# A change to a kernel

A Trainium2 kernel in raw Bass. Each change is traced through the code before it is run; then its result is given, and at the end why.

## The inputs

From the reference program:

~~~python
kernel_name = 'mk_prb_d1_jaxref_r4_9857e3'
_drawn_inputs = setup_inputs
def setup_inputs(seed: int=0):
    np.random.seed(seed)
    _w = jnp.asarray
    def _L0_attn_setup():
        import jax, jax.numpy as jnp
        import numpy as np
        import math
        DIM, NHEAD, WINDOW = (256, 16, 128)
        DK = DIM // NHEAD
        key = jax.random.key(seed)
        k1, k2, k3 = jax.random.split(key, 3)
        x = jax.random.normal(k1, (4, 512, DIM), dtype=jnp.float32)
        w_qkv = jax.random.normal(k2, (3 * DIM, DIM), dtype=jnp.float32) * (1.0 / math.sqrt(DIM))
        w_proj = jax.random.normal(k3, (DIM, DIM), dtype=jnp.float32) * (1.0 / math.sqrt(DIM))
        return {'x': x, 'w_qkv': w_qkv, 'w_proj': w_proj}
    _L0_attn_in = _L0_attn_setup()
    def _L0_ffn_setup():
        import jax, jax.numpy as jnp
        import numpy as np
        B, S, H, I, E, K = (2, 128, 256, 128, 64, 8)
        key = jax.random.key(seed)
        ks = jax.random.split(key, 8)
        return {'hidden_states': jax.random.normal(ks[0], (B, S, H), dtype=jnp.float32), 'router_w': jax.random.normal(ks[1], (H, E), dtype=jnp.float32) * 0.02, 'shared_gate_w': jax.random.normal(ks[2], (H, I), dtype=jnp.float32) * 0.02, 'shared_up_w': jax.random.normal(ks[3], (H, I), dtype=jnp.float32) * 0.02, 'shared_down_w': jax.random.normal(ks[4], (I, H), dtype=jnp.float32) * 0.02, 'expert_gate_k': jax.random.normal(ks[5], (E, H, I), dtype=jnp.float32) * 0.02, 'expert_up_k': jax.random.normal(ks[6], (E, H, I), dtype=jnp.float32) * 0.02, 'expert_down_k': jax.random.normal(ks[7], (E, I, H), dtype=jnp.float32) * 0.02}
    _L0_ffn_in = _L0_ffn_setup()
    _d = {'L0_attn_x': _L0_attn_in['x'], 'L0_attn_w_qkv': _L0_attn_in['w_qkv'], 'L0_attn_w_proj': _L0_attn_in['w_proj'], 'L0_ffn_router_w': _L0_ffn_in['router_w'], 'L0_ffn_shared_gate_w': _L0_ffn_in['shared_gate_w'], 'L0_ffn_shared_up_w': _L0_ffn_in['shared_up_w'], 'L0_ffn_shared_down_w': _L0_ffn_in['shared_down_w'], 'L0_ffn_expert_gate_k': _L0_ffn_in['expert_gate_k'], 'L0_ffn_expert_up_k': _L0_ffn_in['expert_up_k'], 'L0_ffn_expert_down_k': _L0_ffn_in['expert_down_k']}
    _x0 = _d['L0_attn_x']
    _d['L0_attn_x'] = jax.random.normal(jax.random.fold_in(jax.random.key(seed), 1), (4, 1024, 256), dtype=_x0.dtype)
    del _x0
    return _d
def setup_inputs(seed=0):
    import zlib
    import numpy as np
    out = dict(_drawn_inputs(seed))
    spreads = {}
    factors = {'L0_ffn_router_w': 8.0,
     'L0_ffn_shared_gate_w': 4.846,
     'L0_ffn_shared_up_w': 4.784,
     'L0_ffn_shared_down_w': 4.809,
     'L0_ffn_expert_gate_k': 8.0,
     'L0_ffn_expert_up_k': 8.0,
     'L0_ffn_expert_down_k': 8.0}
    for name, (base, spread) in spreads.items():
        noise = np.random.default_rng([zlib.crc32(name.encode()), seed]).standard_normal(out[name].shape)
        drawn = base * np.exp(spread * noise) if base else spread * noise
        out[name] = jnp.asarray(drawn.astype(out[name].dtype))
    for name, factor in factors.items():
        out[name] = (out[name] * factor).astype(out[name].dtype)
    return out
~~~

## The kernel

This version passes the check below. Parts that the changes do not touch are left out, as marked.

~~~python
from contextlib import ExitStack
from itertools import count
import numpy as np
import concourse.bass as bass
from concourse import mybir
F32 = mybir.dt.float32
BF16 = mybir.dt.bfloat16
F16 = mybir.dt.float16
I32 = mybir.dt.int32
ALU = mybir.AluOpType
ACT = mybir.ActivationFunctionType
AX = mybir.AxisListType
P = 128
B, T, D = 4, 1024, 256
NTOK = B * T
# ... lines 16 to 18 left out
NE, K, I = 64, 8, 128
# ... lines 20 to 22 left out
CH = 512
NCH = NTOK // CH
# ... lines 25 to 34 left out
NB_ROUTED = (NTOK * K) // P + NE
W_COL = D
ROW = D + NE
WCOLS = 2 * 2 * I + D
XR = 16
WR = 16
WARM = 8
# ... lines 42 to 46 left out
VALUE = IOTA + NB_ROUTED
NCONST = VALUE + NTILE
LAG = 2
# ... lines 50 to 60 left out
def project(nc, ctx, x, w_qk, w_vr, w_exp, c_f32, keep):
# ... lines 62 to 64 left out
    before, ones_b = cb[:, P:2 * P], cb[:, 2 * P:3 * P]
    def sb(name, shape, dt=F32):
        return ctx.enter_context(nc.sbuf_tensor(name, shape, dt))
    def sem(name):
        return ctx.enter_context(nc.semaphore(name))
    parts = keep["wb"][:, 0:WARM * WCOLS].bitcast(BF16).rearrange("p (j o n t) -> p j o n t", j=2, o=4, n=NSPLIT)
    rows = sb("rows", [P, NROWS, TPC, ROW])
    wqk = sb("wqk", [P, 2, 2 * D])
    wvr = sb("wvr", [P, 2, D + NE])
# ... lines 74 to 76 left out
    both = sb("ex_and_affinities", [P, 2, 2, TPC, NE])
    ex, aff = both[:, 0, :, :, :], both[:, 1, :, :, :]
    two = sb("marked_and_weights", [P, 2, TPC, NE])
    marked, weights = two[:, 0, :, :], two[:, 1, :, :]
    best = sb("best", [P, TPC, K])
    rsum = sb("rsum", [P, 2, 2, TPC])
    XT, QK, VR, CNT = 0, 2, 5, 7
    totals = banks[CNT][:, TPC * NE:(TPC + 1) * NE]
    consts_in, weights_in = sem("consts_in"), sem("weights_in")
    x_in = [sem(f"x_in{c}") for c in range(NCH)]
    consts_ready = sem("consts_ready")
    dve_a, dve_b, dve_c = sem("dve_a"), sem("dve_b"), sem("dve_c")
    xn_ready, turned, xT_ready = sem("xn_ready"), sem("turned"), sem("xT_ready")
    qk_ready, hi_ready, rest_ready, mid_ready, lo_ready = (
        sem("qk_ready"), sem("hi_ready"), sem("rest_ready"), sem("mid_ready"), sem("lo_ready"))
    parts_out, rows_out, w_sh, shared_in = keep["parts_out"], keep["rows_out"], keep["w_sh"], keep["shared_in"]
    vr_ready, vr_free, ex_ready, aff_ready = sem("vr_ready"), sem("vr_free"), sem("ex_ready"), sem("aff_ready")
    chosen_ready, share_ready, count_ready, count_read = (
        sem("chosen_ready"), sem("share_ready"), sem("count_ready"), sem("count_read"))
    weights_ready, rows_ready = sem("weights_ready"), sem("rows_ready")
# ... lines 97 to 107 left out
    def sync(sp):
# ... lines 109 to 115 left out
        for c in range(1, NCH):
            load(c)
        sp.dma_start(w_sh[:, :], w_exp[NE, :, :]).then_inc(shared_in, 16)
        for c in range(NCH):
            for o in range(2 if c == NCH - 1 else 4):
# ... lines 121 to 125 left out
    def scalar(act):
# ... lines 127 to 129 left out
        def take_vr(c, t):
# ... lines 131 to 135 left out
            nc.scalar.activation(ex[:, c % 2, t, :], banks[VR + t % 2][:, D:D + NE], ACT.Exp, scale=-1.0
# ... lines 137 to 150 left out
        for c in range(NCH):
# ... lines 152 to 160 left out
            if c + 1 < NCH:
# ... lines 162 to 166 left out
        take_mid(NCH - 1, 3)
        for o in (2, 3):
            act.wait_ge(lo_ready, (NCH - 1) * 4 + o + 1)
            store_part(act, NCH - 1, o)
    def gpsimd(pool):
        for c in range(NCH):
# ... lines 173 to 181 left out
            nc.gpsimd.tensor_tensor(rows[:, c % NROWS, :, W_COL:W_COL + NE], weights[:, :, :],
                                    rsum[:, c % 2, 1, :].unsqueeze(2).to_broadcast([P, TPC, NE]),
                                    ALU.mult).then_inc(rows_ready, 1)
    def vector(dve):
        var, cho = Chain(dve, dve_a), Chain(dve, dve_b)
        def columns(c):
            first = 0 if c == 0 else (c - 1) % 2 * TPC
            return first, slice(0, TPC if c in (0, NCH - 1) else 2 * TPC)
# ... lines 190 to 210 left out
        def halve(c):
            _, w = columns(c)
            var.wait()
            var.done(nc.vector.tensor_scalar(small[:, 7, w].bitcast(I32), small[:, 3, w].bitcast(I32), 1, None,
                                             ALU.logical_shift_right))
        def guess(c):
            _, w = columns(c)
            var.wait()
            var.done(nc.vector.tensor_scalar(small[:, 6, w].bitcast(I32), small[:, 7, w].bitcast(I32), -1.0, MAGIC,
# ... lines 220 to 285 left out
        def count(c):
            dve.wait_ge(count_ready, c + 1)
            dve.wait_ge(dve_c, c + 1)
            nc.vector.tensor_tensor(slot[:, (c + 1) * TPC:(c + 2) * TPC, :],
                                    banks[CNT][:, 0:TPC * NE].rearrange("p (t e) -> p t e", t=TPC),
                                    base[:, c + 1:c + 2, :].to_broadcast([P, TPC, NE]), ALU.add)
            nc.vector.tensor_tensor(base[:, c + 2, :], base[:, c + 1, :], totals, ALU.add).then_inc(dve_c, 1)
            dve.sem_inc(count_read, 1)
# ... lines 294 to 299 left out
        nc.vector.tensor_copy(iota[:, :], consts[:, IOTA:IOTA + NB_ROUTED])
# ... lines 301 to 304 left out
        for c in range(NCH):
            if c > 0:
                leave(c - 1, 3)
            if c + 1 < NCH:
                normalise(c + 1)
            if c + 3 < NCH:
                moments(c + 3)
            n = c + 2
            if n % 2 and n < NCH:
# ... lines 314 to 354 left out
        leave(NCH - 1, 3)
        count(NCH - 1)
    def tensor(pe, ahead):
# ... lines 358 to 365 left out
        def count(c):
# ... lines 367 to 371 left out
            nc.tensor.matmul(banks[CNT][:, 0:TPC * NE], before, tiles(0, TPC), start=True, stop=False,
                             skip_group_check=True)
            for t in range(1, TPC):
                nc.tensor.matmul(banks[CNT][:, t * NE:TPC * NE], ones_b, tiles(0, TPC - t), start=False,
# ... lines 376 to 380 left out
        def values_affinities(c, t):
            reach(pe, vr_free, c * TPC + t - 1)
            for h in range(2):
                done = nc.tensor.matmul(banks[VR + t % 2][:, 0:D + NE],
# ... lines 385 to 398 left out
        for c in range(NCH):
# ... lines 400 to 406 left out
            if c + 1 < NCH:
# ... lines 408 to 411 left out
        count(NCH - 1)
# ... lines 413 to 416 left out
def load_weights(sp, keep, w_exp, e):
    place = e % WR
    sp.dma_start(keep["wb"][:, place * WCOLS:(place + 1) * WCOLS], w_exp[e, :, :]).then_inc(keep["w_in"][place], 16)
def fields(engine, table, n, at, most):
    regs = [engine.alloc_register(f"entry_{next(NUMBER)}") for k in range(n)]
    engine.load(regs, table[0:1, bass.ds(at, n)])
    return [bass.RuntimeValue.of_register_unchecked(reg, min_val=0, max_val=most) for reg in regs]
def unpack(words, k, most):
    word = words[k // PACK]
    return ((word >> (PACK_BITS * (k % PACK))) & ((1 << PACK_BITS) - 1)).with_bounds(min_val=0, max_val=most)
def expert_of(words, k):
    return unpack(words, k, NE - 1)
def place_of(words, k):
    word = words[k // PACK]
    return ((word >> (PACK_BITS * (k % PACK))) & (WR - 1)).with_bounds(min_val=0, max_val=WR - 1)
def route(nc, ctx, keep, w_exp, left):
    meta_d = keep["meta_d"]
    consts, chosen, base, slot, iota, xT_all = keep["routing"]
    meta, packed, idx8, slot_ids, banks = (keep[name] for name in ("meta", "packed", "idx8", "slot_ids", "banks"))
    ident, res, w_sh, ends_row = keep["ident"], keep["res"], keep["w_sh"], keep["ends_row"]
    def sb(name, shape, dt=F32):
        return ctx.enter_context(nc.sbuf_tensor(name, shape, dt))
    def sem(name):
        return ctx.enter_context(nc.semaphore(name))
    HB = 3
    hot_b = left["rows"].rearrange("p n t c -> p (n t c)").bitcast(F16).rearrange("p (n k b) -> p n k b", n=HB, k=K)
    hot_l = left["rest"].rearrange("p n t -> p (n t)").bitcast(F16).rearrange("p (n k l) -> p n k l", n=HB, k=K)
    hot_v = [tile.bitcast(F16).rearrange("p (k l) -> p k l", k=K) for tile in
             (consts[:, 0:K * P // 2], *(chosen.rearrange("p n e -> p (n e)")[:, h * K * P:(h + 1) * K * P]
                                         for h in range(2)))]
    gate = left["wqk"]
    aT = left["both"].rearrange("p a c t e -> p a (c t e)")
    place_i = left["two"].rearrange("p a t e -> p a (t e)").bitcast(I32)
    place_2 = keep["wp"].rearrange("p h c -> p (h c)").bitcast(F16).rearrange("p (a x two) -> p a x two", a=2, two=2)
    free = left["wvr"].rearrange("p h c -> p (h c)")
    top8 = free[:, 0:NTILE * K].rearrange("p (n k) -> p n k", k=K)
    blk = free[:, NTILE * K:NTILE * K + 4 * NE].rearrange("p (k e) -> p k e", e=NE)
    junk = free[:, NTILE * K + 4 * NE:NTILE * K + 5 * NE]
    blk_i = free[:, NTILE * K + 5 * NE:NTILE * K + 6 * NE].bitcast(I32)
    upper = slot_ids.bitcast(F32)
    cols = sb("cols", [P, MB])
    meta_c = sb("meta_c", [P, MB], I32)
    unused = sb("unused", [P, NB_ROUTED], F16)
    value = consts[:, VALUE:VALUE + NTILE]
    IDLE = NTOK // 2 // P
    dve_r, meta_ready, meta_out, meta_in = sem("dve_r"), sem("meta_ready"), sem("meta_out"), sem("meta_in")
    lanes_ready, lanes_scaled, blocks_ready, hot_used, tokens_ready, packed_ready = (
        sem("lanes_ready"), sem("lanes_scaled"), sem("blocks_ready"), sem("hot_used"), sem("tokens_ready"),
        sem("packed_ready"))
    parts_out, rows_out, shared_in = (keep[name] for name in ("parts_out", "rows_out", "shared_in"))
    unused_ready = sem("unused_ready")
    rows_stored, gu_ready, gate_ready, act_ready, x_put, y_ready, y_taken, tick = (
        sem("rows_stored"), sem("gu_ready_s"), sem("gate_ready_s"), sem("act_ready_s"),
        sem("x_put"), sem("y_ready_s"), sem("y_taken_s"), sem("route_tick"))
    rest_ready, vr_free, count_read, lo_ready, rows_ready, counted = (
        left[name] for name in ("rest_ready", "vr_free", "count_read", "lo_ready", "rows_ready", "counted"))
    G, NUMS, U, Y = 0, 2, 4, 6
    def sync(sp):
        for j in range(2):
            sp.wait_ge(parts_out[j], 16 * 16 * (NCH // 2))
        for j in range(NROWS):
            sp.wait_ge(rows_out[j], 16 * len(range(j, NCH, NROWS)))
        sp.sem_inc(rows_stored, 1)
        for e in range(WARM):
            load_weights(sp, keep, w_exp, e)
        sp.wait_ge(meta_ready, 1)
        sp.dma_start(meta_d.rearrange("o (c p) -> p (o c)", p=P), meta_c[:, :],
                     allow_slow_non_contiguous=True).then_inc(meta_out, 16)
        sp.wait_ge(meta_out, 16)
        sp.dma_start(meta[:, :], meta_d).then_inc(meta_in, 16)
    def vector(dve):
        chain = Chain(dve, dve_r)
        dve.wait_ge(counted, NCH + 1)
        def product(c):
            dve.wait_ge(gate_ready, c + 1)
            if c > 1:
                dve.wait_ge(y_ready, (c - 1) * 2)
            nc.vector.tensor_tensor(aT[:, c % 2, :], gate[:, c % 2, :], banks[U + c % 2], ALU.mult
                                    ).then_inc(act_ready, 1)
        chain.done(nc.vector.tensor_scalar(blk_i[:, :], base[:, NCH + 1, :], float(P - 1), None, ALU.add))
        chain.wait()
        chain.done(nc.vector.tensor_scalar(blk_i[:, :], blk_i[:, :], 7, None, ALU.logical_shift_right))
        chain.wait()
        nblk, ends, some, one = (blk[:, k, :] for k in range(4))
        starts = nblk
        chain.done(nc.vector.tensor_copy(nblk, blk_i[:, :]))
        chain.done(nc.vector.memset(one, 1.0))
        chain.wait()
        chain.done(nc.vector.tensor_tensor_scan(ends, one, nblk, 0.0, ALU.mult, ALU.add))
        chain.done(nc.vector.tensor_scalar(some, nblk, 0.0, None, ALU.is_gt))
        chain.wait()
        chain.done(nc.vector.tensor_tensor(starts, ends, nblk, ALU.subtract))
        chain.wait()
        chain.done(nc.vector.tensor_scalar(starts, starts, float(P), 1.0, ALU.mult, ALU.add))
        chain.wait()
        mine = slot[:, TPC:, :]
        chain.done(nc.vector.tensor_tensor(mine, mine, starts.unsqueeze(1).to_broadcast([P, NTILE, NE]), ALU.add))
        chain.wait()
        for n in range(NTILE):
            chain.done(nc.vector.max(top8[:, n, :], slot[:, TPC + n, :]))
        dve.wait_ge(rows_ready, NCH)
        product(0)
        chain.wait()
        chain.done(nc.vector.tensor_scalar(idx8[:, :, :], top8[:, :, :], -(MINE + 1.0), None, ALU.add))
        chain.wait()
        flat = idx8.rearrange("p n k -> p (n k)")
        chain.done(nc.vector.tensor_scalar(place_i[:, 0, :], flat, P - 1, None, ALU.bitwise_and))
        chain.done(nc.vector.tensor_scalar(place_i[:, 1, :], flat, 7, None, ALU.logical_shift_right))
        chain.wait()
        chain.done(nc.vector.tensor_copy(place_2[:, :, :, :],
                                         place_i[:, :, :].unsqueeze(3).to_broadcast([P, 2, NTILE * K, 2])))
        product(1)
        chain.wait()
        def one_hot(hot, which, n, width):
            numbers = iota[:, 0:width].rearrange("p (x two) -> p x two", two=2).unsqueeze(1)
            places = place_2[:, which, n * K:(n + 1) * K, :].unsqueeze(2)
            shape = [P, K, width // 2, 2]
            return nc.vector.tensor_tensor(hot.rearrange("p k (x two) -> p k x two", two=2),
                                           numbers.to_broadcast(shape), places.to_broadcast(shape), ALU.is_equal)
        def table():
            for c in range(MB):
                chain.done(nc.vector.scalar_tensor_tensor(
                    junk[:, :], ends, consts[:, 6 * P + c:6 * P + c + 1], one, ALU.is_le, ALU.mult,
                    accum_out=cols[:, c:c + 1]))
                chain.wait()
            chain.done(nc.vector.tensor_scalar(meta_c[:, :], cols[:, :], float(NE - 1), None, ALU.min))
            chain.done(nc.vector.tensor_copy(ends_row[:, :], ends[0:1, :]))
            chain.wait()
            dve.sem_inc(meta_ready, 1)
        for n in range(NTILE):
# ... lines 547 to 549 left out
            elif n == 0:
                dve.wait_ge(lo_ready, NCH * 4)
# ... lines 552 to 556 left out
            one_hot(hot_b[:, n % HB, :, :], 1, n, NB_ROUTED).then_inc(blocks_ready, 1)
            if t == 1 and c < NCH - 2:
                product(c + 2)
            if n == TPC - 1:
                nc.vector.tensor_scalar(unused[:, :], iota[:, :], ends[:, NE - 1:NE], float(IDLE), ALU.is_ge,
# ... lines 562 to 564 left out
        nums = [banks[NUMS + k][:, 0:NB_ROUTED] for k in range(2)]
# ... lines 566 to 571 left out
    def gpsimd(pool):
        parts = meta.rearrange("o (w k) -> o w k", k=PACK)
        pool.wait_ge(meta_in, 16)
        pool.sem_inc(tick, 1)
        nc.gpsimd.tensor_copy(packed[:, :], parts[:, :, PACK - 1]).then_inc(packed_ready, 1)
        for k in range(PACK - 2, -1, -1):
            done = 2 * (PACK - 2 - k) + 1
            pool.wait_ge(packed_ready, done)
            pool.sem_inc(tick, 1)
# ... lines 581 to 583 left out
            pool.sem_inc(tick, 1)
            nc.gpsimd.tensor_tensor(packed[:, :], packed[:, :], parts[:, :, k], ALU.add
                                    ).then_inc(packed_ready, 1)
    def scalar(act):
        def silu(c):
            act.wait_ge(gu_ready, c + 1)
# ... lines 590 to 596 left out
        def take(c):
            for h in range(2):
                n = c * TPC + 2 * h
                act.wait_ge(y_ready, c * 2 + h + 1)
                nc.scalar.copy(res[:, n:n + 2, :].rearrange("p n c -> p (n c)"), banks[Y + h]
                               ).then_inc(y_taken, 1)
            if c + 1 < NCH:
# ... lines 604 to 616 left out
        for n in range(NTILE):
            c, t = divmod(n, TPC)
            scale(n)
            if t == 0 and c > 0 and c + 2 < NCH:
                silu(c + 2)
            if t == 1 and c > 0 and c + 1 < NCH:
                take(c + 1)
    def gate_up(pe, c, part):
# ... lines 625 to 630 left out
        if part == 1:
            last.then_inc(gu_ready, 1)
# ... lines 633 to 635 left out
    def tensor(pe):
        def down(c, h):
# ... lines 638 to 647 left out
            last.then_inc(y_ready, 1)
        def hots(n):
# ... lines 650 to 652 left out
            for k in range(K):
                done = nc.tensor.matmul(banks[bank][:, 0:NB_ROUTED], hot_v[n % HB][:, k, :], hot_b[:, n % HB, k, :],
                                        start=(n % (NTILE // 2) == 0 and k == 0),
                                        stop=(n % (NTILE // 2) == NTILE // 2 - 1 and k == K - 1),
                                        skip_group_check=True)
            if n == 2 * TPC:
                pe.wait_ge(unused_ready, 1)
                done = nc.tensor.matmul(banks[NUMS][:, 0:NB_ROUTED], iota[0:1, 0:P], unused[0:1, :], start=False,
# ... lines 661 to 667 left out
        pe.wait_ge(count_read, NCH)
# ... lines 669 to 674 left out
        for n in range(NTILE):
            c, t = divmod(n, TPC)
            hots(n)
            if t < 2 and c + 3 < NCH:
                gate_up(pe, c + 3, t)
            if t >= 2 and c + 2 < NCH:
                down(c + 2, t - 2)
        pe.wait_ge(hot_used, NTILE)
        pe.sem_inc(tokens_ready, 1)
    return (sync, scalar, gpsimd, vector, tensor), ahead
LOADS = 1 + len(K_RUNS)
def load_stack(sp, keep, g, q, half, k):
    first, n, part = (0, KS // DK, 0) if k == 0 else K_RUNS[k - 1]
    which = min(k, 1)
    sp.dma_start(keep["qk"][first * DK:(first + n) * DK, q, which, :, half * CH:(half + 1) * CH],
                 keep[("q_d", "k_d")[which]][bass.ds(g, 1), half, part:part + n, :, :, :]
                 .rearrange("g n d h t -> (g n d) h t")).then_inc(keep["qk_in"][q][half], 16)
def load_stacks(sp, keep, g, q, half):
    for k in range(LOADS):
        load_stack(sp, keep, g, q, half, k)
def experts(nc, ctx, keep, w_exp):
    rows_d, y_d = keep["rows_d"], keep["y_d"]
    ident, ends_row, packed, slot_ids, banks, wb = (
        keep[name] for name in ("ident", "ends_row", "packed", "slot_ids", "banks", "wb"))
    def sb(name, shape, dt=F32):
        return ctx.enter_context(nc.sbuf_tensor(name, shape, dt))
    def sem(name):
        return ctx.enter_context(nc.semaphore(name))
    def sems(name, n):
        return [sem(f"{name}{i}") for i in range(n)]
    NW, NX, NB, LEAD, XLEAD = 4, 4, 4, 4, 6
    ys = sb("ys", [P, YR, 2, D])
    xb = sb("xb", [P, XR, ROW])
    idx_ring = sb("idx_ring_x", [P, 2, XR], I32)
    xT = sb("xTe", [P, NX, 2, P])
    gate = sb("gate", [P, NB, P])
    aT = sb("aT", [P, NB, P])
    wgu = keep["spare"].rearrange("p (n h c) -> p n h c", n=NW, h=2)
    x_in, w_in, y_out = sems("xb_in", XR), keep["w_in"], keep["y_out"]
    idx_ready = sem("idx_ready_x")
    px_ready, xT_ready, wgu_ready, gu_ready, gate_ready, act_ready = (
        sem("px_ready"), sem("xTe_ready"), sem("wgu_ready"), sem("gu_ready"), sem("gate_ready"), sem("act_ready"))
    y_ready, ys_ready, landed = sem("y_ready"), sem("ys_ready"), sem("landed")
    tick = sem("tick")
    PX, GU, Y = 0, 2, 6
    LAST = NB_ROUTED // XR - 1
    assert NB_ROUTED % XR == 0 and LAST > 1 and LAST % 2 == 1 and MB * P >= NB_ROUTED + WR
    def first(i):
        return isinstance(i, int) and i == 0
    def exists(i, r):
        return not isinstance(i, int) or i * XR + r < NB_ROUTED
    def reach(engine, semaphore, i, n):
        if not first(i) or n > 0:
            engine.wait_ge(semaphore, i * XR + n)
    def every(engine, step):
        step(0)
        with engine.Fori(1, LAST) as i:
            step(i)
        step(LAST)
    with nc.Block() as block:
        @block.sync
        def _(sp):
            def relay(e):
                sp.wait_ge(w_in[e % WR], 16 * (e // WR + 1))
                sp.sem_inc(landed, 1)
            def load(e):
                if e >= WR:
                    end = sp.value_load(ends_row[0:1, e - WR:e - WR + 1], min_val=0, max_val=NB_ROUTED)
                    sp.wait_ge(y_ready, end + 1)
                load_weights(sp, keep, w_exp, e)
            for e in range(WARM - LAG):
                relay(e)
            for e in range(WARM, NE):
                load(e)
                relay(e - LAG)
            for e in range(NE - LAG, NE):
                relay(e)
            for k in range(4 * LOADS):
                q, half, part = k // (2 * LOADS), k // LOADS % 2, k % LOADS
                sp.wait_ge(y_ready, NB_ROUTED - 8 * (4 * LOADS - k) + 1)
                load_stack(sp, keep, q, q, half, part)
        @block.gpsimd
        def _(pool):
            def step(i, q):
                if not first(i) or q > 1:
                    pool.wait_ge(ys_ready, i * (2 * XR) + (q - 1) * XR)
                    pool.sem_inc(tick, 1)
                nc.gpsimd.tensor_copy(idx_ring[:, q, :], slot_ids[:, bass.ds(i * (2 * XR) + q * XR, XR)]
                                      ).then_inc(idx_ready, 1)
                pool.wait_ge(idx_ready, i * 2 + q + 1)
                for r in range(XR):
                    if not first(i) or q > 0:
                        pool.wait_ge(ys_ready, i * (2 * XR) + (q * XR + r - XR + 1))
                        pool.sem_inc(tick, 1)
                    nc.gpsimd.indirect_dma_start(
                        out=xb[:, r, :], out_offset=None, in_=rows_d,
                        in_offset=bass.IndirectOffsetOnAxis(ap=idx_ring[:, q, r:r + 1], axis=0)
                    ).then_inc(x_in[r], 16)
            for q in range(2):
                step(0, q)
            with pool.Fori(1, (LAST + 1) // 2) as i:
                for q in range(2):
                    step(i, q)
            nc.gpsimd.memset(keep["qk"][KS:KM, :, 1, :, :], 1.0)
        @block.tensor
        def _(pe):
            def turn_x(i, r):
                pe.wait_ge(x_in[r % XR], i * 16 + 16 * (r // XR + 1))
                reach(pe, xT_ready, i, r - 1)
                for h in range(2):
                    last = nc.tensor.transpose(banks[PX + r % 2][:, h * P:(h + 1) * P],
                                               xb[:, r % XR, h * P:(h + 1) * P], ident[:, :])
                last.then_inc(px_ready, 1)
            def gate_up(i, r):
                pe.wait_ge(wgu_ready, i * XR + r + 1)
                pe.wait_ge(xT_ready, i * XR + r + 1)
                reach(pe, act_ready, i, r - NB + 1)
                for part in range(2):
                    for h in range(2):
                        last = nc.tensor.matmul(banks[GU + r % NB][:, part * P:(part + 1) * P],
                                                wgu[:, r % NW, h, part * I:(part + 1) * I], xT[:, r % NX, h, :],
                                                start=(h == 0), stop=(h == 1))
                last.then_inc(gu_ready, 1)
            def down(i, r, at):
                reach(pe, ys_ready, i, r - 1)
                pe.wait_ge(act_ready, i * XR + r + 1)
                nc.tensor.matmul(banks[Y + r % 2][:, 0:D], aT[:, r % NB, :], wb[:, bass.ds(at + 4 * I, D)],
                                 start=True, stop=True).then_inc(y_ready, 1)
            def step(i):
                words = fields(pe, packed, XR // PACK, i * (XR // PACK), WORD)
                at = [place_of(words, k) * WCOLS for k in range(XR)]
# ... lines 806 to 811 left out
            pe.sem_inc(y_ready, 1)
# ... lines 813 to 818 left out
        def _(act):
            def copy_x(i, r):
                reach(act, gu_ready, i, r - NX + 1)
# ... lines 822 to 824 left out
            def silu(i, r):
                reach(act, act_ready, i, r - NB + 1)
                act.wait_ge(gu_ready, i * XR + r + 1)
                nc.scalar.activation(gate[:, r % NB, :], banks[GU + r % NB][:, 0:P], ACT.Silu).then_inc(gate_ready, 1)
            def copy_w(i, r, words):
                act.wait_ge(landed, expert_of(words, r) + 1)
                reach(act, gu_ready, i, r - NW + 1)
                nc.scalar.copy(wgu[:, r % NW, :, :].rearrange("p h c -> p (h c)"),
                               wb[:, bass.ds(place_of(words, r) * WCOLS, 4 * I)]).then_inc(wgu_ready, 1)
            def store(i, r):
                act.wait_ge(ys_ready, i * XR + r)
                buffer = (r - 2) // 2 % YR
                act.dma_start(y_d[bass.ds(i * (XR * P) + (r - 2) * P, 2 * P), :].rearrange("(n p) c -> p n c", p=P),
# ... lines 838 to 849 left out
            for r in range(NW):
                copy_w(0, r, words)
            for r in range(XLEAD):
                copy_x(0, r)
                if r >= NW:
                    copy_w(0, r, words)
                if r >= XLEAD - LEAD + 1:
                    silu(0, r - (XLEAD - LEAD + 1))
            every(act, step)
            store(LAST, XR)
        @block.vector
        def _(dve):
            def product(i, r):
                dve.wait_ge(gate_ready, i * XR + r + 1)
                if not first(i) or r - NB + 1 > 0:
                    dve.wait_ge(y_ready, i * XR + (r - NB + 2))
                nc.vector.tensor_tensor(aT[:, r % NB, :], gate[:, r % NB, :], banks[GU + r % NB][:, P:2 * P], ALU.mult
                                        ).then_inc(act_ready, 1)
            def take_y(i, r, e):
                if r % 2 == 0 and (not first(i) or r >= 2 * YR):
                    dve.wait_ge(y_out[r // 2 % YR], i * (16 * XR // (2 * YR)) + 16 * (r // (2 * YR)))
                dve.wait_ge(y_ready, i * XR + r + 2)
                nc.vector.tensor_scalar(ys[:, r // 2 % YR, r % 2, :], banks[Y + r % 2][:, 0:D],
                                        xb[:, r % XR, bass.ds(e + W_COL, 1)], None, ALU.mult).then_inc(ys_ready, 1)
            def step(i):
                words = fields(dve, packed, XR // PACK, i * (XR // PACK), WORD)
                for r in range(XR):
                    take_y(i, r, expert_of(words, r))
                    if exists(i, r + LEAD - 1):
                        product(i, r + LEAD - 1)
            for r in range(LEAD - 1):
                product(0, r)
            every(dve, step)
def attend(nc, ctx, keep, onorm, w_proj):
    y_d, y_out, qk, qk_in = keep["y_d"], keep["y_out"], keep["qk"], keep["qk_in"]
    ident, cb, v_sb, idx8, banks, res = (keep[name] for name in ("ident", "cb", "v_sb", "idx8", "banks", "res"))
    ident_b, mask_prev, mask_next = (cb[:, k * P:(k + 1) * P] for k in (0, 3, 4))
    both_masks = cb[:, 3 * P:5 * P]
    def sb(name, shape, dt=F32):
        return ctx.enter_context(nc.sbuf_tensor(name, shape, dt))
    def sem(name):
        return ctx.enter_context(nc.semaphore(name))
    def sems(name, n):
        return [sem(f"{name}{i}") for i in range(n)]
    LA = TT
    HT = TT // 2
    HTOK = HT * P
    CUT = HT + 1
    yg = sb("yg", [P, 2, K, D])
    va = sb("va", [P, HG, TT, 32])
    mask_q = sb("mask_q", [P, 3 * P])
    masked = sb("masked", [P, 2, 3 * P])
    nmax = sb("nmax", [P, HG, TT])
    nmax_b = [sb(f"nmax_b{k}", [P, HG, 2, b - a], BF16) for k, (a, b) in enumerate(((0, CUT), (CUT, TT)))]
    nmaxT = sb("nmaxT", [2 * HG * CUT, 2, P], BF16)
    pT = sb("pT", [P, 2 * HG, 3 * P])
    oT = sb("oT", [P, T])
    rec = sb("rec", [P, 2, HT, HG])
    idx_ring = sb("idx_ring", [P, 2, K], I32)
    S1, S2, OB = 0, 3, 6
    RING = 3
    va_const, va_ready = sem("va_const"), sem("va_ready")
    nrow_in = sems("nrow_in", 2)
    s1_ready, s1_free = sem("s1_ready"), sem("s1_free")
    hi_done, nmax_ready, rec_ready = sem("hi_done"), sem("nmax_ready"), sem("rec_ready")
    s2_ready, p_ready, pv_done, o_read = sem("s2_ready"), sem("p_ready"), sem("pv_done"), sem("o_read")
    dve_tick, pe_tick, mask_ready = sem("dve_tick"), sem("pe_tick"), sem("mask_ready")
    idx_ready, pool_tick, y_in, y_summed, y_added = (
        sem("idx_ready"), sem("pool_tick"), sems("y_in", 2), sem("y_summed"), sem("y_added"))
    def is_first(g):
        return isinstance(g, int) and g == 0
    def reach(engine, semaphore, value):
        if not isinstance(value, int) or value > 0:
            engine.wait_ge(semaphore, value)
    def window(i):
        return max(i - 1, 0), min(i + 2, TT)
    def q_ahead(g, j):
        ahead, i = divmod(j + LA, TT)
        return None if isinstance(g, int) and g + ahead >= NG else (ahead, i)
    NAHEAD = HG * TT
    PER_GROUP = NAHEAD + 4
    M_LATE, O_0, O_1, M_EARLY = range(4)
    TURN_AT = 0, 2, 3, 5
    def base(g):
        return NAHEAD + 1 if is_first(g) else g * PER_GROUP + (2 * NAHEAD + 3 - PER_GROUP)
    def is_last(g):
        return isinstance(g, int) and g == NG - 1
    def ahead_entry(g, j, hh):
        if isinstance(g, int) and g < 0:
            return j * HG + hh + (TURN_AT[M_EARLY] < j)
        turns = (M_LATE, M_EARLY) if is_first(g) else range(4)
        return base(g) + (j * HG + hh + sum(TURN_AT[k] < j for k in turns))
    def turn_entry(g, k):
        if isinstance(g, int) and g < 0:
            return HG * (TURN_AT[k] + 1)
        if is_first(g):
            return base(g) + HG * (TURN_AT[k] + 1) + (k == M_EARLY)
        if is_last(g):
            return base(g) + k
        return base(g) + (HG * (TURN_AT[k] + 1) + k)
    assert PER_GROUP % RING == 0
    def like(g):
        return g if isinstance(g, int) else 2
    def ring_bank(entry):
        return banks[S1 + entry % RING]
    def key_bank(j, hh):
        return banks[S2 + (j * HG + hh) % 3]
    def key_back(j, hh):
        return {0: 2, 1: 2, 2: 5}.get(j * HG + hh, 3)
    PARTS = (0, CUT), (CUT, TT)
    SUMS = {(1, 0): (0, 0), (1, 2): (0, 1), (2, 0): (0, 2), (2, 1): (0, 3), (2, 3): (0, 4),
            (5, 0): (1, 0), (5, 2): (1, 1), (6, 0): (1, 2), (6, 1): (1, 3), (6, 3): (1, 4)}
    def one_by_one(engine, group):
        group(0)
        with engine.Fori(1, NG - 1) as g:
            group(g)
        group(NG - 1)
    def every(engine, group):
# ... lines 968 to 974 left out
    with nc.Block() as block:
        @block.sync
        def _(sp):
# ... lines 978 to 983 left out
            def group(g, b, q):
                if not is_first(g) and not is_last(g):
# ... lines 986 to 997 left out
        def _(pe):
# ... lines 999 to 1031 left out
            def turn_maxima(done, part, g, k):
# ... lines 1033 to 1035 left out
                pe.sem_inc(pe_tick, 1)
# ... lines 1037 to 1059 left out
            def step(g, b, q, j):
# ... lines 1061 to 1071 left out
                exists = j > 0 or not is_first(g)
# ... lines 1073 to 1082 left out
                if j == TURN_AT[O_0] and not is_first(g):
                    turn_outputs(g * 2 - 1, 0, g, O_0)
                if j == TURN_AT[O_1] and not is_first(g):
# ... lines 1086 to 1102 left out
        def _(act):
# ... lines 1104 to 1110 left out
            def copy_slots(i, h):
                reach(act, y_in[h], i * (16 * K))
                nc.scalar.copy(idx_ring[:, h, :].unsqueeze(1), idx8[:, bass.ds(i * 2 + h, 1), :]).then_inc(idx_ready, 1)
            def copy_values(g, half):
                for hh in range(HG):
                    last = nc.scalar.copy(va[:, hh, half * HT:(half + 1) * HT, 0:DK],
                                          v_sb[:, bass.ds(g * HG + hh, 1), half * HT:(half + 1) * HT, :]
                                          .rearrange("p o t d -> p (o t) d"))
                last.then_inc(va_ready, 1)
            def copy_outputs(g, half):
                act.wait_ge(pv_done, g * TT + (HT + 1, TT)[half])
                if not is_first(g):
                    act.wait_ge(s1_ready, turn_entry(g, O_0 + half) + 1)
                nc.scalar.copy(oT[:, half * HTOK:(half + 1) * HTOK], banks[OB + half]).then_inc(o_read, 1)
            def group(g):
                for j in range(TT):
                    for hh in range(HG):
                        exponentials(g, j, hh)
                        if hh == 1:
                            if j == 1 and not is_first(g):
# ... lines 1131 to 1146 left out
        def _(dve):
# ... lines 1148 to 1151 left out
            def maxima(g, i, hh):
# ... lines 1153 to 1156 left out
                dve.sem_inc(dve_tick, 1)
# ... lines 1158 to 1175 left out
            def normalise(of, half, g, k):
                dve.wait_ge(s1_ready, turn_entry(g, k) + 1)
                o = ring_bank(turn_entry(like(g), k)).rearrange("p (t h c) -> p t h c", t=HT, h=HG)
                nc.vector.reciprocal(rec[:, half, :, :], o[:, :, :, DK]).then_inc(rec_ready, 1)
                dve.wait_ge(rec_ready, of * 2 + (half + 1))
                dst = onorm[:, half * HT:(half + 1) * HT, bass.ds(of, 1), :]
                nc.vector.tensor_tensor(dst.rearrange("p t o (h d) -> p t (o h) d", h=HG), o[:, :, :, 0:DK],
                                        rec[:, half, :, :].unsqueeze(3).to_broadcast([P, HT, HG, DK]),
                                        ALU.mult).then_inc(s1_free, 1)
            def combine(g, h, part):
                n = g * 2 + h
                def add(to, a, b):
                    nc.vector.tensor_tensor(to, a, b, ALU.add).then_inc(y_summed, 1)
                if part == 0:
                    dve.wait_ge(y_in[h], g * (16 * K) + 16 * K)
                    add(yg[:, h, 0:2, :], yg[:, h, 0:2, :], yg[:, h, 4:6, :])
                elif part == 1:
                    add(yg[:, h, 2:4, :], yg[:, h, 2:4, :], yg[:, h, 6:8, :])
                elif part == 2:
                    dve.wait_ge(y_summed, n * 4 + 2)
                    add(yg[:, h, 0:2, :], yg[:, h, 0:2, :], yg[:, h, 2:4, :])
                elif part == 3:
                    dve.wait_ge(y_summed, n * 4 + 3)
                    add(yg[:, h, 0, :], yg[:, h, 0, :], yg[:, h, 1, :])
                else:
                    dve.wait_ge(y_summed, n * 4 + 4)
                    r = res[:, bass.ds(n, 1), :].rearrange("p o c -> p (o c)")
                    nc.vector.tensor_tensor(r, r, yg[:, h, 0, :], ALU.add).then_inc(y_added, 1)
            def group(g):
                for j in range(TT):
                    for hh in range(HG):
                        if not is_last(g):
                            maxima(g, j, hh)
                        if (j, hh) in SUMS:
                            combine(g, *SUMS[j, hh])
                    if j == TURN_AT[M_LATE]:
                        copy_maxima(g, 1, g, M_LATE)
                    if j == TURN_AT[O_0] and not is_first(g):
                        normalise(g - 1, 0, g, O_0)
                    if j == TURN_AT[O_1] and not is_first(g):
                        normalise(g - 1, 1, g, O_1)
                    if j == 4 and not is_last(g):
                        split_maxima(g, 0)
                    if j == TURN_AT[M_EARLY] and not is_last(g):
                        copy_maxima(g + 1, 0, g, M_EARLY)
                    if j == 7 and not is_last(g):
                        split_maxima(g, 1)
            for i in range(TT):
                for hh in range(HG):
                    maxima(-1, i, hh)
                if i + 1 in (CUT, TT):
                    split_maxima(-1, (i + 1) // TT)
                if i == TURN_AT[M_EARLY]:
                    copy_maxima(0, 0, -1, M_EARLY)
            one_by_one(dve, group)
            for half in range(2):
                normalise(NG - 1, half, NG - 1, O_1 + 1 + half)
        @block.gpsimd
        def _(pool):
            PACE, EARLY = HG * TT // (2 * K), 2
            def gather(i, h):
                if not is_first(i):
                    pool.wait_ge(y_added, i * 2 + (h - 1))
                    pool.sem_inc(pool_tick, 1)
                pool.wait_ge(idx_ready, i * 2 + (h + 1))
                pool.sem_inc(pool_tick, 1)
                for k in range(K):
                    scores = (h - 1) * K * PACE + k * PACE - EARLY
                    if k >= EARLY and not (is_first(i) and h == 0):
                        pool.wait_ge(s2_ready, i * (HG * TT) + scores)
                        pool.sem_inc(pool_tick, 1)
                    nc.gpsimd.indirect_dma_start(
                        out=yg[:, h, k, :], out_offset=None, in_=y_d,
                        in_offset=bass.IndirectOffsetOnAxis(ap=idx_ring[:, h, k:k + 1], axis=0)).then_inc(y_in[h], 16)
            nc.gpsimd.memset(va[:, :, :, DK + 1:32], 0.0).then_inc(va_const, 1)
            nc.gpsimd.memset(va[:, :, :, DK:DK + 1], 1.0).then_inc(va_const, 1)
            for r in range(YR):
                pool.wait_ge(y_out[r], 16 * (NB_ROUTED // (2 * YR)))
                pool.sem_inc(pool_tick, 1)
            gather(0, 0)
            gather(0, 1)
            with pool.Fori(1, NTILE // 2) as i:
                for h in range(2):
                    gather(i, h)
def merge(nc, ctx, keep, onorm, out):
    ident, banks, res = (keep[name] for name in ("ident", "banks", "res"))
    def sb(name, shape, dt=F32):
        return ctx.enter_context(nc.sbuf_tensor(name, shape, dt))
    def sem(name):
        return ctx.enter_context(nc.semaphore(name))
    wp, wp_in = keep["wp"], keep["wp_in"]
    oT2 = sb("oT2", [P, 2, 2, P])
    turned, turned_read, proj_ready, proj_read, stored = (
        sem("turned_o"), sem("turned_read"), sem("proj_ready"), sem("proj_read"), sem("stored"))
    heads = onorm.rearrange("p t (b g) c -> p t b (g c)", b=B)
    with nc.Block() as block:
        @block.sync
        def _(sp):
            for n in range(NTILE):
                sp.wait_ge(proj_read, n + 1)
                sp.dma_start(out[n, :, :], res[:, n, :]).then_inc(stored, 16)
            sp.wait_ge(stored, 16 * NTILE)
        @block.tensor
        def _(pe):
            def turn(n):
                if n > 1:
                    pe.wait_ge(turned_read, n - 1)
                for h in range(2):
                    last = nc.tensor.transpose(banks[n % 2][:, h * P:(h + 1) * P],
                                               heads[:, n % TT, n // TT, h * P:(h + 1) * P], ident[:, :])
                last.then_inc(turned, 1)
            turn(0)
            turn(1)
            pe.wait_ge(wp_in, 16)
            for n in range(NTILE):
                if n + 2 < NTILE:
                    turn(n + 2)
                pe.wait_ge(turned_read, n + 1)
                if n > 1:
                    pe.wait_ge(proj_read, n - 1)
                for h in range(2):
                    last = nc.tensor.matmul(banks[2 + n % 2][:, 0:D], oT2[:, n % 2, h, :], wp[:, h, :],
                                            start=(h == 0), stop=(h == 1))
                last.then_inc(proj_ready, 1)
        @block.scalar
        def _(act):
            for n in range(NTILE):
                if n > 1:
                    act.wait_ge(proj_ready, n - 1)
                act.wait_ge(turned, n + 1)
                nc.scalar.copy(oT2[:, n % 2, :, :].rearrange("p h q -> p (h q)"), banks[n % 2][:, 0:D]
                               ).then_inc(turned_read, 1)
        @block.vector
# ... lines 1309 to 1313 left out
def build(nc, x, w_qk, w_vr, w_proj, w_exp, c_f32, out):
    with ExitStack() as ctx:
        def sb(name, shape, dt=F32):
            return ctx.enter_context(nc.sbuf_tensor(name, shape, dt))
# ... lines 1318 to 1320 left out
        keep = {
# ... lines 1322 to 1324 left out
            "y_d": dram("expert_rows", (NB_ROUTED * P, D)),
            "meta_d": dram("block_table", (1, MB * P), I32),
# ... lines 1327 to 1330 left out
            "meta": sb("block_table_row", [1, MB * P], I32),
            "ends_row": sb("ends_of_experts", [1, NE], I32),
            "idx8": sb("slots_of_tokens", [P, NTILE, K], I32),
            "slot_ids": sb("tokens_of_slots", [P, NB_ROUTED], I32),
            "packed": sb("packed_table", [1, MB * P // PACK], I32),
# ... lines 1336 to 1342 left out
            "w_in": [ctx.enter_context(nc.semaphore(f"wb_in{i}")) for i in range(WR)],
        }
        both = sb("wb_and_xT_all_or_onorm", [P, WARM * WCOLS + 2 * NTOK])
        big = both[:, WARM * WCOLS:].rearrange("p (h n) -> p h n", h=2)
        keep["wb"], keep["spare"] = both[:, 0:WR * WCOLS], both[:, WR * WCOLS:]
        assert 2 * NTOK == (WR - WARM) * WCOLS + 4 * 4 * I
        with ExitStack() as routing:
            def rt(name, shape, dt=F32):
                return routing.enter_context(nc.sbuf_tensor(name, shape, dt))
            keep["routing"] = (rt("consts_f32", [P, NCONST]), rt("chosen", [P, TPC + NTILE, NE], BF16),
                               rt("base", [P, NCH + 2, NE]), rt("slot", [P, TPC + NTILE, NE]),
                               rt("iota", [P, NB_ROUTED], F16), big)
            with ExitStack() as inner:
                first, left = project(nc, inner, x, w_qk, w_vr, w_exp, c_f32, keep)
                then, ahead = route(nc, inner, keep, w_exp, left)
# ... lines 1358 to 1379 left out
        with ExitStack() as inner:
            experts(nc, inner, keep, w_exp)
# ... lines 1382 to 1386 left out
def constants():
# ... lines 1388 to 1397 left out
    f[:, IOTA:IOTA + NB_ROUTED] = np.arange(NB_ROUTED)[None, :]
# ... lines 1399 to 1401 left out
def kernel(L0_attn_x, L0_attn_w_qkv, L0_attn_w_proj, L0_ffn_router_w, L0_ffn_shared_gate_w,
# ... lines 1403 to 1412 left out
    gu = np.concatenate([gates, ups], axis=2).reshape(NE + 1, 2, P, 2 * I).transpose(0, 2, 1, 3)
    arrays = {
# ... lines 1415 to 1417 left out
        "w_vr": halves(np.concatenate([w_qkv[2 * D:3 * D].T, np.asarray(L0_ffn_router_w)], axis=1)),
        "w_proj": halves(np.asarray(L0_attn_w_proj).T),
        "w_exp": np.ascontiguousarray(np.concatenate([gu.reshape(NE + 1, P, 4 * I), downs], axis=2)),
# ... lines 1421 to 1429 left out
~~~

## The check

Each version is built for the chip and then run in the instruction-level simulator with its race detector on. The run must end, and the outputs must be finite and agree with the reference within bounds. A version can fail by a data race, a semaphore race, a deadlock, NaN or inf, wrong values, a read of memory that it has not written, or a refusal by the build. The simulator fills memory that was never written with NaN and refuses most reads of bytes that still belong to an earlier tile.

## Change 1, to the kernel above

~~~diff
--- before.py
+++ after.py
@@ -906,6 +906,8 @@
     oT = sb("oT", [P, T])
     rec = sb("rec", [P, 2, HT, HG])
     idx_ring = sb("idx_ring", [P, 2, K], I32)
+    idx_col = sb("idx_col", [P, K], I32)
+    col_ready = sem("col_ready")
     S1, S2, OB = 0, 3, 6
     RING = 3
     va_const, va_ready = sem("va_const"), sem("va_ready")
@@ -1234,19 +1236,19 @@
         def _(pool):
             PACE, EARLY = HG * TT // (2 * K), 2
             def gather(i, h):
-                if not is_first(i):
-                    pool.wait_ge(y_added, i * 2 + (h - 1))
-                    pool.sem_inc(pool_tick, 1)
                 pool.wait_ge(idx_ready, i * 2 + (h + 1))
                 pool.sem_inc(pool_tick, 1)
                 for k in range(K):
                     scores = (h - 1) * K * PACE + k * PACE - EARLY
+                    if k == 0 and not is_first(i):
+                        pool.wait_ge(y_added, i * 2 + (h - 1))
                     if k >= EARLY and not (is_first(i) and h == 0):
                         pool.wait_ge(s2_ready, i * (HG * TT) + scores)
-                        pool.sem_inc(pool_tick, 1)
+                    nc.gpsimd.tensor_copy(idx_col[:, k:k + 1], idx_ring[:, h, k:k + 1]).then_inc(col_ready, 1)
+                    pool.wait_ge(col_ready, i * (2 * K) + (h * K + k + 1))
                     nc.gpsimd.indirect_dma_start(
                         out=yg[:, h, k, :], out_offset=None, in_=y_d,
-                        in_offset=bass.IndirectOffsetOnAxis(ap=idx_ring[:, h, k:k + 1], axis=0)).then_inc(y_in[h], 16)
+                        in_offset=bass.IndirectOffsetOnAxis(ap=idx_col[:, k:k + 1], axis=0)).then_inc(y_in[h], 16)
             nc.gpsimd.memset(va[:, :, :, DK + 1:32], 0.0).then_inc(va_const, 1)
             nc.gpsimd.memset(va[:, :, :, DK:DK + 1], 1.0).then_inc(va_const, 1)
             for r in range(YR):
~~~

### Trace

1. The diff, in order.
 - Hunk 1 adds `idx_col`, `[P, K]` I32 with K = 8 (32 bytes per partition), and the semaphore `col_ready`.
 - Hunk 2 drops the early `y_added` wait with its tick, and puts that wait at k = 0.
 - It drops the tick after the `s2_ready` wait.
 - It adds, per k, a Pool copy from `idx_ring[:, h, k:k+1]` to `idx_col[:, k:k+1]` and a wait on `col_ready`.
 - The gather's offset operand becomes `idx_col[:, k:k+1]`.

2. Legality and space. `sb` and `sem` are defined before the new lines in `attend`. The copy is I32 to I32, SBUF to SBUF, on Pool, which touches no PSUM. Growth is 32 bytes, so a space sum is not needed.

3. Does `col_ready` count right? Each gather makes 8 increments, and each i makes 16. At (0,0,0) the wait is 1. At (0,1,0) it is 9, after 8 + 1 copies. At (5,1,3) it is 5·16 + 8 + 4 = 92, after 80 + 8 + 4 copies. At (15,1,7) it is 256, with NTILE // 2 = 16. Every wait equals the increments so far, and Pool alone increments it, so no other increment can satisfy it early. It also orders the copy before the gather that reads it, as the Trainium skill's GPSIMD Engine Reference demands for reads that may cross Q7 cores.

4. Is `idx_ring` filled before the new copy reads it? `pool.wait_ge(idx_ready, i * 2 + (h + 1))` still stands ahead of the loop. Can ScalarE overwrite it too early? `copy_slots` has `reach(act, y_in[h], i * (16 * K))`, and each gather is issued after its column's copy has completed. All eight gathers landed therefore imply all eight copies done. The ring stays protected.

5. Does moving `y_added` expose `yg`? It now sits at k = 0, ahead of that gather's first DMA. With N = 2i + h, the wait is N − 1: combines 0 to N − 2 are complete. Half h of `yg` was last used by N − 2, so it is free. At N = 2 the wait is 1, combine 0. For N = 0 and 1 neither half has an earlier user. That hazard stays covered.

6. Do the removed ticks matter? `pool_tick` has no printed wait. The `s2_ready` and `y_added` waits still precede the copy on the Pool queue, and the DMA follows the copy's completion wait. No deadlock edge is added: the copy needs only `idx_ring` and the waits already required.

7. When may `idx_col[:, k]` be overwritten? It has no h dimension, so gather N and gather N − 1 share each column. By hand, `gather(0, 0)` issues eight indirect DMAs reading columns 0 to 7. `gather(0, 1)` then waits `idx_ready` ≥ 2, ticks, skips `y_added` since `is_first(i)`, skips `s2_ready` since k = 0 < EARLY, and writes `idx_col[:, 0:1]`.
 The reader is DMA (0,0,0), whose completion is counted in `y_in[0]`. Pool never waits `y_in`. Could `idx_ready` carry it? `copy_slots(0, 1)` looks only at `y_in[1]`, with value 0, so its own wait proves nothing about `y_in[0]`. The omitted caller's order is unseen.

8. A middle trip: N = 10 (i = 5, h = 0). `y_added` ≥ 9 proves combines 0 to 8, so gather 8 landed. `idx_ready` ≥ 11 rests on `y_in[0]` for gather 8 again. Gather 9, which read the same column, is covered by neither. At k = 2, `s2_ready` is a TensorE progress count used for pacing; it does not cover gather 9. N = 31 is the same: gather 29 is proved, gather 30 is not. The protection is two gathers deep while the buffer is one deep.

9. Does Pool issue order rescue it? The Trainium skill's DMA page gives the completion semaphore as the ordering a kernel author has. Its GPSIMD page says a pair of Q7 cores generates descriptors and that consecutive Pool instructions are not a barrier between the cores. Another core may thus write its 16 partitions of column k while the earlier gather's index read is pending. The `col_ready` wait covers copy completion, not the read by an older DMA.

10. Weighing. Counts, legality, `idx_ring` and `yg` hold. The new write to `idx_col` against the previous gather's offset read has no printed ordering, first at (0,1,0) and then throughout the loop. A data race is forecast; misdirected rows would be a timing-dependent consequence. The remaining doubt is whether the index read is treated as finished when Pool issues the DMA.

Verdict before the run: it fails with a data race (chance of passing: 20 in 100).

### Result

The version failed with a data race.

~~~text
RaceCondition: Single-core race (core 0)
WRITE(idx_col) without proper synchronization with prior op READ(idx_col) that updates y_in0 to 16, but this WRITE only waited on y_in0 >= 0.
Prior Instruction I-10041 :  PL DMACopy out=[dt.float32@yg_set:[[4096, 128], [1, 256]]] in=[dt.float32@expert_rows_set:[[256, 40960], [1, 256]], dt.int32@idx_col_set:[[8, 128], [1, 1]], R[Pool_last_index_10039]] queue=qPoolDynamic mode=Copy oob_is_err=True cce_op=AluOpType.bypass single_packet=False ant_dge_precooked=False  update:S[y_in0]+=16
Current Instruction I-10079 :  PL TensorCopy out=[dt.int32@idx_col_set:[[8, 128], [1, 1]]] in=[dt.int32@idx_ring_set+8:[[16, 128], [1, 1]]]  update:S[col_ready]++1
~~~

## Trying a fix

Step 7 found it: current I-10079 is the idx_col column 0 copy from idx_ring+8, so h = 1; prior I-10041 is gather(0, 0), k = 0, updating y_in0 to 16. Separate columns per h let the existing two-gather protection of yg cover idx_col too.

~~~diff
--- before.py
+++ after.py
@@ -907,5 +907,5 @@
     rec = sb("rec", [P, 2, HT, HG])
     idx_ring = sb("idx_ring", [P, 2, K], I32)
-    idx_col = sb("idx_col", [P, K], I32)
+    idx_col = sb("idx_col", [P, 2, K], I32)
     col_ready = sem("col_ready")
     S1, S2, OB = 0, 3, 6
@@ -1245,9 +1245,9 @@
                     if k >= EARLY and not (is_first(i) and h == 0):
                         pool.wait_ge(s2_ready, i * (HG * TT) + scores)
-                    nc.gpsimd.tensor_copy(idx_col[:, k:k + 1], idx_ring[:, h, k:k + 1]).then_inc(col_ready, 1)
+                    nc.gpsimd.tensor_copy(idx_col[:, h, k:k + 1], idx_ring[:, h, k:k + 1]).then_inc(col_ready, 1)
                     pool.wait_ge(col_ready, i * (2 * K) + (h * K + k + 1))
                     nc.gpsimd.indirect_dma_start(
                         out=yg[:, h, k, :], out_offset=None, in_=y_d,
-                        in_offset=bass.IndirectOffsetOnAxis(ap=idx_col[:, k:k + 1], axis=0)).then_inc(y_in[h], 16)
+                        in_offset=bass.IndirectOffsetOnAxis(ap=idx_col[:, h, k:k + 1], axis=0)).then_inc(y_in[h], 16)
             nc.gpsimd.memset(va[:, :, :, DK + 1:32], 0.0).then_inc(va_const, 1)
             nc.gpsimd.memset(va[:, :, :, DK:DK + 1], 1.0).then_inc(va_const, 1)
~~~

With N = 2i + h, a column's earlier reader is gather N - 2. From i = 1, y_added >= N - 1 precedes the copies, and combine N - 2 waited for all eight DMAs on y_in[h]. At i = 0 both halves are unused. The col_ready counts stay unchanged. The table grows from 32 to 64 bytes per partition; space and a hidden fault from the dropped ticks are the small remaining risks. Chance of passing: 88 in 100.

The patched version passed the check.

The run confirms that a column set per half of `idx_col` closes the race, and that neither the extra 32 bytes per partition nor the dropped ticks break the check; the patched version was not run on a chip. The patch cures the fault and adds no wait: the existing `y_added` wait now covers the table. The per-column staging stays whole. The three edits were tested only together.

## Why change 1 failed

The message supplies the rule: an indirect DMA's index read stays open until its completion increment. Before the change, ScalarE's `reach(act, y_in[h], i * (16 * K))` guarded the offsets.

Chip harm is unclear. The Trainium skill's DMA page names the completion semaphore as the ordering to rely on. Yet `col_ready` reaches 8 before the rewrite, and each Q7 queue is strict FIFO, so the generating cores have passed DMA (0,0,0), the reader of column 0.

The trace in hindsight. Step 7 decided it, and step 8's account of protection two gathers deep over a buffer one deep also gave the measure of the repair: the patched version makes the buffer as deep as the protection, and it passes.

Step 9 is weaker than it reads. "while the earlier gather's index read is pending" leaves out that copies k = 1 to 7 each completed on all eight cores between DMA (0,0,0) and the rewrite of column 0, so the two-core argument does not establish chip harm.

Step 7 noted that the caller of `copy_slots` is left out; the message shows that no `y_in0` wait was inherited. The doubt in step 10, whether an issued DMA's index read counts as finished, is settled for the checker only: it does not. The failing run reported only the pair at (0,1,0); the later trips in step 8 follow from the printed waits.

To carry over. When an indirect DMA's offsets are staged through a new buffer, count how many gathers its slots span and check that each overwrite is ordered after the completion of the DMA that read the slot, for example by a wait, directly or through another engine's wait, for that DMA's completion semaphore. A wait on the staging copy covers only copy before DMA, not DMA before the next copy.
